# A change to a kernel

A Trainium2 kernel in raw Bass. Each change is traced through the code before it is run; then its result is given, and at the end why.

## The inputs

The reference program's inputs, by name, type and shape:

~~~text
x: float32 [3125, 256]
src: int32 [50000]
dst: int32 [50000]
L0_gnn_W1: float32 [3, 256, 256]
L0_gnn_b1: float32 [3, 256]
L0_gnn_W2: float32 [3, 256, 256]
L0_gnn_b2: float32 [3, 256]
L0_gnn_eps: float32 [3]
L0_gnn_gamma: float32 [3, 256]
L0_gnn_beta: float32 [3, 256]
L0_mix_w_qkv: float32 [256, 768]
L0_mix_b_qkv: float32 [768]
L0_mix_norm_g: float32 [256]
L0_mix_norm_b: float32 [256]
L0_mix_w_fc1: float32 [256, 768]
L0_mix_b_fc1: float32 [768]
L0_mix_w_fc2: float32 [768, 256]
L0_mix_b_fc2: float32 [256]
L0_ffn_router_w: float32 [8, 256]
L0_ffn_w1: float32 [8, 256, 256]
L0_ffn_b1: float32 [8, 256]
L0_ffn_w2: float32 [8, 256, 256]
L0_ffn_b2: float32 [8, 256]
~~~

## The kernel

This version passes the check below. Parts that the changes do not touch are left out, as marked.

~~~python
import math
import concourse.bass as bass
from concourse import mybir
from contextlib import ExitStack
def pipelined(eng, steps, count, unroll=2, head=2):
    lag = max(l for l, _ in steps)
    start = -(-(lag + head) // unroll) * unroll
    end = count // unroll * unroll
    def peeled(i):
        for l, fn in steps:
            if 0 <= i - l < count:
                fn(i - l, (i - l) % unroll, (i - l) // unroll)
# ... lines 13 to 23 left out
TOKEN_GROUPS = [14, 11]
def units_of(tiles):
# ... lines 26 to 32 stand in the diff
    fp16 = mybir.dt.float16
    fp8 = mybir.dt.float8e4
# ... lines 35 to 37 left out
    N, D = x.shape
    E = src.shape[0]
    L = gW1.shape[0]
    X = router_w.shape[0]
    F = w_fc1.shape[1]
    P = 125
    NT = N // P
    KD = D // 128
    KF = F // 128
    HD = 64
    ET = E // P
    CH = 4 * P
    NC = -(-N // CH)
    EPS = 1e-5
    KW = 17
    WIN = 128 * KW
# ... lines 54 to 57 left out
    assert NT * P == N and ET * P == E and NT == 4 * (NG - 1) + 1 and L == 3
    GROUPS = [(sum(TOKEN_GROUPS[:g]), n) for g, n in enumerate(TOKEN_GROUPS)]
    UNITS = [units_of(n) for n in TOKEN_GROUPS]
    group_of = [g for g, n in enumerate(TOKEN_GROUPS) for _ in range(n)]
    unit_base = [sum(UNITS[:g]) for g in range(len(GROUPS))]
# ... lines 63 to 69 stand in the diff
        def sb(name, shape, dt=fp32):
            return ctx.enter_context(nc.sbuf_tensor(name, shape, dt))
        def sem(name):
            return ctx.enter_context(nc.semaphore(name))
        def sems(name, n=2):
            return [ctx.enter_context(nc.semaphore(f"{name}{i}")) for i in range(n)]
        TABLE = -(-NT * NT * P // 4)
        HS = NT * D
        ident = sb("ident", [128, 128])
        zT = sb("zT", [128, KD, N])
        HsA = sb("HsA", [P, NT, 2, D], fp16)
# ... lines 81 to 88 stand in the diff
            def take(parts, *shape, dt=fp32):
                n = 1
                for d in shape:
                    n *= d
                words = n if dt in (fp32, i32) else (n + 1) // 2
                v = area[0:parts, where[0]:where[0] + words]
                where[0] += words
                assert where[0] <= end, (where, end)
                if dt != fp32:
                    v = v.bitcast(dt)[:, 0:n]
                if len(shape) == 2:
                    v = v.rearrange("p (a b) -> p a b", a=shape[0])
                if len(shape) == 3:
                    v = v.rearrange("p (a b c) -> p a b c", a=shape[0], b=shape[1])
                return v
            return take
        take = carve(small)
        eps8 = take(128, L)
        half = take(128, 1)
        st = take(P, 4, 6)
        mv = take(P, NT, 2)
# ... lines 110 to 118 stand in the diff
        rkcol = take(128, 1)
        badcol = take(128, 1)
        bad_f = take(1, 2)
# ... lines 122 to 137 stand in the diff
        tTt = take(128, 3, KD, P)
        W1 = take(128, KD, D)
        W2 = take(128, KD, D)
        b2bc = take(P, D)
        gabc = take(P, D)
# ... lines 143 to 151 stand in the diff
        rank8 = take(P, X)
# ... lines 153 to 160 stand in the diff
        below_q = zT[0:1, 1, 4 * TM:4 * TM + QM * X].rearrange("p (q x) -> p q x", x=X)
        free = 4 * TM + QM * X
# ... lines 163 to 168 stand in the diff
        gT = take(128, 2, KF, P)
        wqkv = take(128, KD, 3 * D)
# ... lines 171 to 194 left out
        base = take(P, 2, D)
# ... lines 196 to 215 left out
        take = carve(tokens, 0, 20 * D)
# ... lines 217 to 231 left out
        take = carve(arena, TABLE + 19 * D)
        OH = take(128, 2, (KW + 1) * NI, dt=fp16)
# ... lines 234 to 248 stand in the diff
        onehot = take(P, 2, N)
        s_lg, s_a, s_b, s_o1, s_o2 = take(P, X), take(P, X), take(P, X), take(P, X), take(P, X)
        s_col = take(P, 9)
        take = carve(rows_area)
        iota_n = take(P, N)
        rows = take(P, 2, D)
        src_sb = take(P, ET, dt=i32)
        dst_sb = take(P, ET, dt=i32)
# ... lines 257 to 259 left out
        bank = [ctx.enter_context(nc.psum_tensor(f"bank{i}", [128, 512], fp32)) for i in range(8)]
        s_const, s_clear, s_wld, s_eps = sem("s_const"), sem("s_clear"), sem("s_wld"), sem("s_eps")
        v_own, a_own, p_own = sem("v_own"), sem("a_own"), sem("p_own")
        x_ld, xn_st = sems("x_ld", 4), sem("xn_st")
        s_mv, s_rs, s_xn = sem("s_mv"), sem("s_rs"), sem("s_xn")
        s_xT, s_zT, s_G, s_hi, s_lo = sem("s_xT"), sem("s_zT"), sem("s_G"), sem("s_hi"), sem("s_lo")
        f_pe, f_dve, f_act = sem("f_pe"), sem("f_dve"), sem("f_act")
        w_ld, w_pool, w_dve, w_pe, w_win = sem("w_ld"), sem("w_pool"), sem("w_dve"), sem("w_pe"), sem("w_win")
        m_st, m_xf, m_xb, m_pre = sem("m_st"), sem("m_xf"), sem("m_xb"), sem("m_pre")
        m_mv, m_rs, m_hm, m_res, m_hT, m_hTs = sem("m_mv"), sem("m_rs"), sem("m_hm"), sem("m_res"), sem("m_hT"), sem("m_hTs")
        m_f1, m_g, m_f2, m_out = sem("m_f1"), sem("m_g"), sem("m_f2"), sem("m_out")
        b_oh, b_s4, b_ov, b_rank, b_x, b_rk, b_rkd, b_or = (sem("b_oh"), sem("b_s4"), sem("b_ov"), sem("b_rank"), sem("b_x"),
                                                            sem("b_rk"), sem("b_rkd"), sem("b_or"))
        b_v, b_vs, b_g, b_tab, b_ev, b_max = sem("b_v"), sem("b_vs"), sem("b_g"), sem("b_tab"), sem("b_ev"), sem("b_max")
        d_first, a_first, d_mm, a_add = sem("d_first"), sem("a_first"), sem("d_mm"), sem("a_add")
        l_w, l_m1, l_re, l_m2, l_pre, l_hb = sem("l_w"), sem("l_m1"), sem("l_re"), sem("l_m2"), sem("l_pre"), sem("l_hb")
        l_mv, l_rs, l_be, l_h, l_hi, l_lo = sem("l_mv"), sem("l_rs"), sem("l_be"), sem("l_h"), sem("l_hi"), sem("l_lo")
        l_hT, l_zT, l_xh = sem("l_hT"), sem("l_zT"), sem("l_xh")
# ... lines 278 to 289 stand in the diff
        q_go, q_mlp, q_moe = sem("q_go"), sem("q_mlp"), sem("q_moe")
        q_w, q_z, q_tab, q_iota, q_idx, q_oh, q_mm, q_add = (sem("q_w"), sem("q_z"), sem("q_tab"), sem("q_iota"), sem("q_idx"),
                                                             sem("q_oh"), sem("q_mm"), sem("q_add"))
        q_row = sems("q_row")
        past = {e.engine: sem(f"past_{n}") for n, e in (('sp', nc.sync), ('pe', nc.tensor), ('dve', nc.vector),
# ... lines 295 to 297 left out
        DENSE = 8 * NC - 8
        AT = [0, NT + 6, NT + 6 + DENSE]
        FIRST = [[t + 9 for t in range(NT)]] + [[AT[l] + (8 + t if t < 8 else min(4 + 8 * (t // 4) + t % 4, DENSE))
                                                 for t in range(NT)] for l in (1, 2)]
        UNIT_AT = AT[2] + DENSE + 2
        UNITS_A_TURN = 1
        TURNS = FIRST[2][NT - 1] + 7
        def due(l, turn):
            return [t for t in range(NT) if FIRST[l][t] == turn]
        def units_due(turn):
            if turn < UNIT_AT:
                return []
            first = (turn - UNIT_AT) * UNITS_A_TURN
            return list(range(first, first + UNITS_A_TURN)) if turn < TURNS - 1 else list(range(first, NUNIT + 4))
# ... lines 312 to 322 left out
        def tile_cols(t, n=1):
            return slice(t * P, (t + n) * P)
# ... lines 325 to 336 left out
        def unit_rows(areas, q):
            at = q - unit_base[unit_group[q]]
            return areas[unit_group[q]][at * 128:(at + 1) * 128, :]
        def group_end(t):
            g = group_of[t]
            return g if t == GROUPS[g][0] + GROUPS[g][1] - 1 else None
        def own(eng, s):
            count, at = [0], {}
            def mark(i, k=None):
                count[0] += 1
                at[k] = count[0]
                i.then_inc(s, 1)
                if k is None:
                    eng.wait_ge(s, count[0])
            def after(k):
                eng.wait_ge(s, at[k])
            return mark, after
        T_WIN = 2
# ... lines 355 to 361 stand in the diff
        @block.sync
        def _(sp):
            sp.dma_start(eps8[:, 0:L], geps.rearrange("(a l) -> a l", a=1).broadcast_to([128, L])).then_inc(s_eps, 16)
            def load_x(first, count, nth):
                rows = x[first * P:(first + count) * P, :].rearrange("(t p) d -> p t d", p=P)
                for r in (slice(0, WIDE), slice(WIDE, P)):
                    sp.dma_start(x_all[r, first:first + count, :], rows[r, :, :]).then_inc(x_ld[nth], 16)
# ... lines 369 to 384 left out
            sp.dma_start(bf2[:, :], b_fc2.rearrange("(a n) -> a n", a=1).broadcast_to([P, D])).then_inc(s_wld, 16)
            sp.wait_ge(w_pool, 1)
            sp.dma_start(dst_next[0:P - 1, :], dst[ET:E].rearrange("(p t) -> p t", t=ET)[:, 0:1]).then_inc(w_ld, 16)
            def layer_weights(l):
# ... lines 389 to 397 left out
                sp.dma_start(b2bc[:, :], gb2[l:l + 1, :].broadcast_to([P, D])).then_inc(l_w, 16)
# ... lines 399 to 403 left out
                sp.dma_start(gabc[:, :], ggamma[l:l + 1, :].broadcast_to([P, D])).then_inc(l_w, 16)
                sp.dma_start(bebc[:, :], gbeta[l:l + 1, :].broadcast_to([P, D])).then_inc(l_w, 16)
            for c in range(5):
                sp.wait_ge(s_xn, 5 * c + 5)
                sp.dma_start(h_dram[5 * c * P:5 * (c + 1) * P, :].rearrange("(t p) d -> p t d", p=P),
                             hrow[:, 5 * c:5 * c + 5, 0:D]).then_inc(xn_st, 16)
            layer_weights(0)
            sp.wait_ge(w_dve, 2)
            for j in range(NT):
                at = sp.value_load(start_i[0:1, j:j + 1], min_val=0, max_val=E - WIN)
                sp.dma_start(wsrc[:, j * KW:(j + 1) * KW], src[bass.ds(at, WIN)].rearrange("(p k) -> p k", p=128)).then_inc(w_win, 16)
                sp.dma_start(wdst[:, j * KW:(j + 1) * KW], dst[bass.ds(at, WIN)].rearrange("(p k) -> p k", p=128)).then_inc(w_win, 16)
            def mix_rows(area, first, n):
                return area[first * P:(first + n) * P, :].rearrange("(t p) d -> p t d", p=P)
# ... lines 418 to 427 stand in the diff
            sp.wait_ge(b_max, 1)
            sp.wait_ge(b_vs, NT)
            sp.wait_ge(m_st, 16 * 5)
            for c in range(5):
                sp.dma_start(x_all[:, 5 * c:5 * c + 5, :], mix_rows(acc_dram, 5 * c, 5)).then_inc(t_mix, 16)
            layer_weights(1)
            layer_weights(2)
            def load_expert(e, s):
                at = X - 1 - e
                sp.dma_start(wall[:, at, 0:2 * D].rearrange("p (k d) -> p k d", k=KD),
                             e_w1[e, :, :].rearrange("(k p) d -> p k d", p=128)).then_inc(s, 16)
                sp.dma_start(wall[:, at, 2 * D:4 * D].rearrange("p (k d) -> p k d", k=KD),
                             e_w2[e, :, :].rearrange("(k p) d -> p k d", p=128)).then_inc(s, 16)
                for k in range(KD):
                    sp.dma_start(wall[:, at, 4 * D + k:4 * D + k + 1],
                                 e_b1[e, k * 128:(k + 1) * 128].rearrange("(p a) -> p a", a=1)).then_inc(s, 16)
            sp.wait_ge(d_mm, KD * NC)
            for e in range(X - LATE):
                load_expert(e, e_w)
            sp.wait_ge(d_mm, 2 * KD * NC)
            for e in range(X - LATE, X):
                load_expert(e, e_late)
            for e in range(X):
                sp.dma_start(b2all[:, X - 1 - e, :], e_b2_rows[e:e + 1, :].broadcast_to([128, D])).then_inc(e_b2, 16)
            def load_unit(q):
                g = unit_group[q]
                if q == unit_base[g]:
# ... lines 455 to 472 stand in the diff
            with sp.If(slow):
                sp.sem_inc(q_go, 1)
# ... lines 475 to 477 left out
                for l in range(L):
                    if l:
                        sp.wait_ge(q_mlp, l * NT * SM * 16 + 16)
                    with sp.Fori(0, NT) as t:
                        sp.wait_ge(q_z, (l * NT + t) * 48 + 16)
                        alone(sp)
                        sp.dma_start(hin[:, :], h_dram[rows_of(t), :]).then_inc(q_z, 16)
# ... lines 485 to 513 left out
        def _(pe):
# ... lines 515 to 640 left out
            def first_sums(t, g):
                end = t == NT - 1
                w, at = (1, t) if end else (2, t - t % 2)
# ... lines 644 to 737 left out
            def token_ranks(g):
                first, n = GROUPS[g]
# ... lines 740 to 892 left out
        def _(dve):
            v = nc.vector
            mark, after = own(dve, v_own)
# ... lines 896 to 1103 left out
            def first_add(t):
                end = t == NT - 1
                w, at = (1, t) if end else (2, t - t % 2)
# ... lines 1107 to 1162 left out
            def token_constants():
                dve.wait_ge(g_bad, 1)
                for e in range(X):
                    v.memset(rank8[:, e:e + 1], float(X - e))
# ... lines 1167 to 1170 left out
                dve.wait_ge(r_const, 1)
            def x2(t):
# ... lines 1173 to 1188 stand in the diff
                lg = logits[:, first:first + n, :]
                r8 = by_row(rank8, n)
# ... lines 1191 to 1200 left out
                step(v.tensor_tensor(a, a, r8, ALU.mult))
                step(v.reduce_max(top[3], a, AX.X))
# ... lines 1203 to 1208 stand in the diff
                a, b, o1, o2 = [r[:, 0:n, :] for r in rt]
                total = bank[4][0:P, n * X:n * X + X]
                tiles, cum, begin = te[:, 1, :], te[:, 2, :], te[:, 3, :]
                step(v.tensor_scalar(te[:, 0, :], total, 63.5, 1.0 / 128, ALU.add, ALU.mult))
                step(v.tensor_scalar(te[:, 0, :], te[:, 0, :], MAGIC, None, ALU.add))
                step(v.tensor_scalar(tiles, te[:, 0, :], MAGIC, None, ALU.subtract))
                step(v.tensor_tensor(pre8[:, :, :], tri8[:, :, :], by_row(tiles, X), ALU.mult))
                step(v.reduce_sum(cum, pre8[:, :, :], AX.X))
                step(v.tensor_tensor(begin, cum, tiles, ALU.subtract))
# ... lines 1218 to 1223 left out
                v.tensor_copy(pos[:, :, first:first + n], posf[:, :, first:first + n]).then_inc(r_pos, 1)
# ... lines 1225 to 1231 left out
                v.tensor_copy(units[0:1, g, 0:Q], q_e).then_inc(u_map, 1)
            slot = {}
            def unit_w(q):
                g = unit_group[q]
                if q == unit_base[g]:
                    dve.wait_ge(u_map, g + 1)
                if q == 0:
                    dve.wait_ge(e_w, 16 * 4 * (X - LATE))
                    dve.wait_ge(d_mm, 2 * KD * NC)
                if q == 1:
                    dve.wait_ge(e_late, 16 * 4 * LATE)
                if q >= 3:
# ... lines 1244 to 1259 stand in the diff
                r = slice(first, first + n)
                dve.wait_ge(r_p, g + 1)
                step(v.tensor_scalar(wrec[:, r], expd[:, r], 1.0, None, ALU.add))
                step(v.reciprocal(wts[:, 0, r], wrec[:, r]))
                step(v.tensor_tensor(wts[:, 1, r], expd[:, r], wts[:, 0, r], ALU.mult))
            def combine(t):
                if t == GROUPS[group_of[t]][0]:
# ... lines 1267 to 1278 stand in the diff
            for turn in range(TURNS):
                j, t0 = turn, turn - 3
# ... lines 1281 to 1335 left out
                if 0 <= turn - AT[1] - 1 < 20:
                    for k in range(2 * (turn - AT[1] - 1) + 1, 2 * (turn - AT[1] - 1) + 3):
                        if k * WORDS < TABLE:
# ... lines 1339 to 1343 left out
                for t in due(2, turn - 5):
                    if group_end(t) is not None:
                        choose(group_end(t))
# ... lines 1347 to 1352 stand in the diff
                    if 0 <= q - 2 < NUNIT:
                        unit_y(q - 2)
                        combine_beside(q - 2)
            for t in range(GROUPS[1][0], NT):
                combine(t)
            slow = dve.value_load(bad[0:1, 0:1], min_val=0, max_val=1)
            with dve.If(slow):
                dve.sem_inc(q_go, 1)
                dve.wait_ge(q_go, 5)
                for l in range(L):
                    with dve.Fori(0, NT) as t:
                        dve.wait_ge(q_z, ((l * NT + t) * 3 + 2) * 16 + 16)
                        alone(dve)
                        v.tensor_copy(zT[:, :, rows_of(t)], bank[0][:, 0:KD * P].rearrange("p (k n) -> p k n", k=KD)).then_inc(q_z, 16)
# ... lines 1367 to 1371 left out
                    for f in range(KD):
                        def one(t, s, turn):
                            if not (isinstance(t, int) and t < 2):
                                dve.wait_ge(q_mm, (l * KD + f) * ET + t - 1)
                            v.tensor_scalar(onehot[:, s, :], iota_n, dst_f[:, bass.ds(t, 1)], 0.125, ALU.is_equal, ALU.mult).then_inc(q_oh, 1)
# ... lines 1377 to 1427 left out
        def _(act):
            a = nc.scalar
            mark, after = own(act, a_own)
# ... lines 1431 to 1441 left out
            for b in range(KD):
                for hh in range(2):
                    r = slice(hh * HD, (hh + 1) * HD)
                    i = a.activation(attn[r, b, r], bank[7][r, b * 128 + hh * HD:b * 128 + (hh + 1) * HD], ACT.Exp,
                                     bias=amax[r, b:b + 1], scale=float(HD) ** -0.5, accum_out=asum[r, b:b + 1])
# ... lines 1447 to 1452 left out
            def mix_gelu(t):
# ... lines 1454 to 1456 left out
                for m in range(KF):
                    i = a.activation(gT[:, t % 2, m, :], bank[4 + 2 * (t % 2) + m // 4][:, tile_cols(m % 4)], ACT.Gelu,
                                     bias=b1p[:, m:m + 1])
# ... lines 1460 to 1480 left out
            def evict(j, g):
# ... lines 1482 to 1484 left out
                a.activation(table[:, j, 4 * g:4 * g + w, :].rearrange("p i d -> p (i d)"),
                             bank[2 + n % 2][0:P, 0:w * P], ACT.Copy, scale=0.125, saturate=False).then_inc(b_ev, 1)
            def relu1(l, t):
# ... lines 1488 to 1492 left out
                for m in range(KD):
                    i = a.activation(tTs[:, n % 2, m, :], bank[6][:, tile_cols(m)], ACT.Relu, bias=b1c[:, m:m + 1], scale=8.0)
                i.then_inc(l_re, 1)
            def normed(t):
                act.wait_ge(l_rs, t + 1)
                a.activation(pre[:, t % 2, :], pre[:, t % 2, :], ACT.Identity, bias=nb[:, t % 2:t % 2 + 1],
                             scale=rs[:, t:t + 1]).then_inc(l_xh, 1)
# ... lines 1500 to 1505 stand in the diff
            def z_next(l, t):
                n = l * NT + t
                act.wait_ge(l_hT, n + 1)
                a.activation(zT[:, :, tile_cols(t)], bank[7 if l == 0 else 5][:, 0:KD * P].rearrange("p (k n) -> p k n", k=KD), ACT.Copy).then_inc(l_zT, 1)
# ... lines 1510 to 1514 left out
            def tok_lgs(t):
                act.wait_ge(t_lg, t + 1)
# ... lines 1517 to 1522 stand in the diff
                    act.wait_ge(u_m1, q - 1)
                a.activation(xT[:, q % 2, :, :].rearrange("p k n -> p (k n)"), bank[0][:, 0:KD * 128], ACT.Copy).then_inc(u_xT, 1)
            def unit_g(q):
# ... lines 1526 to 1528 left out
                for m in range(KD):
                    i = a.activation(gTe[:, q % 2, m, :], bank[1 + q % 2][:, m * 128:(m + 1) * 128], ACT.Gelu,
                                     bias=wcur[:, q % 3, 4 * D + m:4 * D + m + 1])
                i.then_inc(u_g, 1)
            for turn in range(TURNS):
# ... lines 1534 to 1559 left out
                for q in units_due(turn):
                    if q < NUNIT:
# ... lines 1562 to 1567 stand in the diff
                act.sem_inc(q_go, 1)
                act.wait_ge(q_go, 5)
                for l in range(L):
                    act.wait_ge(q_w, WL * (l + 1))
                    with act.Fori(0, NT) as t:
                        act.wait_ge(q_mlp, ((l * NT + t) * SM + 2) * 16 + 16)
                        for m in range(KD):
                            i = a.activation(tTs[:, 0, m, :], bank[0][:, tile_cols(m)], ACT.Relu, bias=b1c[:, m:m + 1], scale=8.0)
# ... lines 1576 to 1578 left out
                with act.Fori(0, NT) as t:
                    act.wait_ge(q_moe, (t * SX + 10) * 16 + 16)
                    a.activation(tTs[:, 0, :, :].rearrange("p k n -> p (k n)"), bank[0][:, 0:KD * P], ACT.Copy).then_inc(q_moe, 16)
                    for e in range(X):
                        act.wait_ge(q_moe, (t * SX + 32 + 5 * e) * 16 + 16)
                        for m in range(KD):
                            i = a.activation(tTs[:, 1, m, :], bank[0][:, tile_cols(m)], ACT.Gelu,
                                             bias=wall[:, X - 1 - e, 4 * D + m:4 * D + m + 1])
                        i.then_inc(q_moe, 16)
        @block.gpsimd
        def _(pool):
            g = nc.gpsimd
            mark, after = own(pool, p_own)
# ... lines 1592 to 1595 left out
            g.affine_select(out=ident[:, :], in_=ident[:, :], compare_op=ALU.not_equal, fill=1.0, base=0,
                            pattern=[[-1, 128]], channel_multiplier=1).then_inc(s_const, 1)
            pool.wait_ge(s_const, 5)
            def rsqrt(r, e, m):
                mark(g.tensor_scalar(e, m, EPS, None, ALU.add))
                return g.tensor_tensor(r, e, half[0:P, :], ALU.pow)
# ... lines 1602 to 1607 stand in the diff
            for t in range(NT):
                norm_rs(t)
# ... lines 1610 to 1620 left out
            def mix_rs(t):
                pool.wait_ge(m_mv, t + 1)
                rsqrt(rs[:, t:t + 1], ve[:, t:t + 1], mv[:, t, 1:2]).then_inc(m_rs, 1)
            def mix_res(t):
                pool.wait_ge(m_pre, t + 1)
                after(("r1", t))
                g.tensor_tensor(x_all[:, t, :], x_all[:, t, :], mpre[:, t % 2, :], ALU.add).then_inc(m_res, 1)
# ... lines 1628 to 1644 left out
            g.affine_select(out=tri[:, :], in_=tri[:, :], compare_op=ALU.is_gt, fill=0.0, base=0,
                            pattern=[[1, 128]], channel_multiplier=-1).then_inc(w_pool, 1)
            pool.wait_ge(w_pool, 3)
            step = mark
            def hb(l, t):
# ... lines 1650 to 1653 left out
                g.tensor_tensor(hrow[:, t, 0:D], hrow[:, t, 0:D], b2bc[:, :], ALU.add).then_inc(l_hb, 1)
            def ln_rs(l, t):
                n = l * NT + t
                pool.wait_ge(l_mv, n + 1)
                rsqrt(rs[:, t:t + 1], ve[:, t:t + 1], mv[:, t, 1:2]).then_inc(l_rs, 1)
# ... lines 1659 to 1666 left out
            def h_low(l, t):
                n = l * NT + t
                pool.wait_ge(l_hi, n + 1)
                Hs = hs_of(l + 1)
                g.tensor_tensor(Hs[:, t, 1, :], hrow[:, t, 0:D], Hs[:, t, 0, :], ALU.subtract).then_inc(l_lo, 1)
# ... lines 1672 to 1680 stand in the diff
                pool.wait_ge(s_clear, 3)
                g.affine_select(out=trie[:, :], in_=trie[:, :], compare_op=ALU.is_gt, fill=0.0, base=0,
                                pattern=[[1, 128]], channel_multiplier=-1).then_inc(r_pool, 1)
                pool.wait_ge(r_pool, 1)
            def second_weight(n):
                first, tiles = GROUPS[n]
                pool.wait_ge(r_d, n + 1)
                g.tensor_tensor(expd[:, first:first + tiles], euler[:, 0:tiles], lead[:, first:first + tiles], ALU.pow).then_inc(r_p, 1)
            def scatter(t, k):
                n = group_of[t]
                if t == 0 and k == 0:
                    pool.wait_ge(u_fill, 16 * NFILL)
                if t == GROUPS[n][0] and k == 0:
# ... lines 1694 to 1718 stand in the diff
                for t in due(0, turn - 1):
                    ln_first(t)
# ... lines 1721 to 1736 left out
                    token_constants()
                if turn == first_end + 6:
# ... lines 1739 to 1752 stand in the diff
                pool.sem_inc(q_go, 1)
                pool.wait_ge(q_go, 5)
                pool.dma_start(src_sb[:, :], src.rearrange("(p t) -> p t", p=P)).then_inc(q_tab, 16)
                pool.dma_start(dst_sb[:, :], dst.rearrange("(p t) -> p t", p=P)).then_inc(q_tab, 16)
                g.iota(iota_n, pattern=[[1, N]], base=0, channel_multiplier=0,
                       allow_small_or_imprecise_dtypes=True).then_inc(q_iota, 1)
                pool.wait_ge(q_tab, 32)
                for l in range(L):
                    pool.wait_ge(q_z, (l + 1) * NT * 48 + 16)
                    for f in range(KD):
                        def edge_rows(t, s, turn):
# ... lines 1764 to 1766 left out
                            g.tensor_copy(idx[:, s:s + 1], src_sb[:, bass.ds(t, 1)]).then_inc(q_idx, 1)
                            pool.wait_ge(q_idx, (l * KD + f) * ET + t + 1)
                            alone(pool)
                            g.indirect_dma_start(out=rows[:, s, :], out_offset=None, in_=h_dram,
                                                 in_offset=bass.IndirectOffsetOnAxis(ap=idx[:, s:s + 1], axis=0)).then_inc(q_row[s], 16)
# ... lines 1772 to 1790 left out
def kernel(**inputs):
# ... lines 1792 to 1796 left out
    arrays, args = {}, []
    for name in _INS:
        a = _np.ascontiguousarray(inputs[name])
        arrays[f"in_{name}"] = a
        args.append(nc.dram_tensor(f"in_{name}", a.shape, _mybir.dt.from_np(a.dtype), kind="ExternalInput").ap())
    shape = tuple(inputs['x'].shape)
    fp32 = _mybir.dt.float32
# ... lines 1804 to 1812 stand in the diff
~~~

## The check

Each version is built for the chip and then run in the instruction-level simulator with its race detector on. The run must end, and the outputs must be finite and agree with the reference within bounds. A version can fail by a data race, a semaphore race, a deadlock, NaN or inf, wrong values, a read of memory that it has not written, or a refusal by the build. The simulator fills memory that was never written with NaN and refuses most reads of bytes that still belong to an earlier tile. The race detector takes semaphore waits and drains, with what follows from them, as order. Queue order serves between TensorE's matmuls and transposes, except in the row-tile case below; on another engine it does not order a compute instruction's write after an earlier compute instruction's read, whatever the distance. It also counts as data races, when nothing orders them, two engines on one PSUM bank and 32-partition quadrant, reads included; two matmuls from different row tiles of one tiling mode into one bank and quadrant; and two Pool instructions in which different Q7 cores both read or both write the same 16 partitions, the cores being counted from each operand's start partition. A wait on an engine's compute instruction covers its earlier compute instructions. Most reads of SBUF or PSUM bytes last written under another tensor's name are refused, padding included.

## Change 1, to the kernel above

~~~diff
--- before.py
+++ after.py
@@ -26,7 +26,7 @@
     return (2 * tiles * P_TOK + N_EXP * 127) // 128
 def graph_block_kernel(nc, x, src, dst, gW1, gb1, gW2, gb2, geps, ggamma, gbeta,
                        w_qkv, b_qkv, norm_g, norm_b, w_fc1, b_fc1, w_fc2, b_fc2,
-                       router_w, e_w1, e_b1, e_w2, e_b2_rows, out, h_dram, acc_dram, xs_drams, ys_drams):
+                       router_w, e_w1, e_b1, e_w2, e_b2_rows, out, h_dram, acc_dram, xs_drams, y_dram):
     fp32 = mybir.dt.float32
     i32 = mybir.dt.int32
     u8 = mybir.dt.uint8
@@ -63,7 +63,7 @@
     unit_group = [g for g, n in enumerate(UNITS) for _ in range(n)]
     NUNIT = sum(UNITS)
     UW = 4 * D + KD
-    XS = 6
+    XS, YS = 6, 12
     ctx = ExitStack()
     with ctx:
         ctx.enter_context(nc.allow_non_contiguous_dma(reason="biases as columns, a few hundred elements"))
@@ -81,8 +81,8 @@
         arena = sb("arena", [128, TABLE + HS])
         rows_area = sb("rows_area", [128, NT * (D + 1)])
         tokens = sb("tokens", [128, NT * D])
-        work = sb("work", [128, 4348])
-        small = sb("small", [128, 330])
+        work = sb("work", [128, 4104])
+        small = sb("small", [128, 325])
         def carve(area, at=0, end=None):
             where = [at]
             end = area.shape[1] if end is None else end
@@ -110,9 +110,9 @@
         ve = take(P, NT)
         rs = take(P, NT)
         st2 = take(P, 2, 6)
-        mv2 = take(P, 2, 2)
+        mv2 = take(P, NT, 2)
         ve2 = take(P, 2)
-        rs2 = take(P, 2)
+        rs2 = take(P, NT)
         nb = take(P, 2)
         b1c = take(128, KD)
         sorted_ok = take(1, 1)
@@ -122,16 +122,13 @@
         bad = take(1, 1, dt=i32)
         rwT = take(128, KD, X)
         euler = take(P, max(TOKEN_GROUPS))
-        lead = take(P, NT)
-        expd = take(P, NT)
-        wrec = take(P, NT)
         hrow = rows_area[0:P, :].rearrange("p (t d) -> p t d", t=NT)
         table8 = arena[0:P, 0:TABLE].bitcast(fp8)
         table = table8[:, 0:NT * NT * P].rearrange("p (j i d) -> p j i d", j=NT, i=NT)
         table_words = arena[0:P, 0:TABLE].bitcast(i32)
         HsB = arena[0:P, TABLE:TABLE + HS].bitcast(fp16).rearrange("p (t a d) -> p t a d", t=NT, a=2)
+        tok = hrow
         x_all = tokens[0:P, :].rearrange("p (t d) -> p t d", t=NT)
-        tok = x_all
         take = carve(work)
         pre = take(P, 2, D)
         tTs = take(128, 2, KD, P)
@@ -143,9 +140,6 @@
         bebc = take(P, D)
         folded = carve(work, 3554)(P, 489, dt=i32)
         logits = take(P, NT, X)
-        wts = take(P, 2, NT)
-        posf = take(P, 2, NT)
-        pos = take(P, 2, NT, dt=i32)
         picks = take(P, NT * X, dt=fp16)
         trie = take(128, 128, dt=fp16)
         ones_e = take(128, 128, dt=fp16)
@@ -153,8 +147,6 @@
         tri8 = take(P, X, X)
         QM = max(UNITS)
         iota_q = take(1, QM)
-        unit_e = take(1, QM)
-        units = take(1, len(GROUPS), QM, dt=i32)
         TM = max(TOKEN_GROUPS)
         rt = [zT[0:P, 0, k * TM * X:(k + 1) * TM * X].rearrange("p (t x) -> p t x", x=X) for k in range(4)]
         tops = zT[0:P, 1, 0:4 * TM].rearrange("p (a t) -> p a t", a=4)
@@ -163,6 +155,17 @@
         pre8 = zT[0:P, 1, free:free + X * X].rearrange("p (a x) -> p a x", a=X)
         te = zT[0:P, 1, free + X * X:free + X * X + 4 * X].rearrange("p (a x) -> p a x", a=4)
         assert 4 * TM * X <= 4 * P and free + X * X + 4 * X <= 4 * P
+        take = carve(zT[:, 0, 4 * P:8 * P])
+        lead = take(P, NT)
+        expd = take(P, NT)
+        wrec = take(P, NT)
+        wts = take(P, 2, NT)
+        posf = take(P, 2, NT)
+        pos = take(P, 2, NT, dt=i32)
+        unit_e = take(1, QM)
+        units = take(1, len(GROUPS), QM, dt=i32)
+        c0 = take(P, NT)
+        c1 = take(P, NT)
         take = carve(arena)
         ones_row = take(1, 128)
         hmT = take(128, 2, KD, P)
@@ -234,15 +237,17 @@
         S2 = take(128, (KW + 2) * NI, dt=fp16)
         S4 = take(128, 2, KW * NI, dt=fp16)
         OHR = take(128, KW, NI, dt=fp16)
+        zeros = carve(arena, TABLE)(128, D + 1)
         WALL = TABLE + HS - X * UW
         wall = arena[:, WALL:].rearrange("p (x w) -> p x w", x=X)
         LATE = -(-(TABLE - WALL) // UW)
         take = carve(arena, 0, WALL)
-        xs = take(128, XS, D)
+        xs = take(128, XS, D + 1)
         xT = take(128, 2, KD, 128)
         gTe = take(128, 2, KD, 128)
         wcur = take(128, 3, UW)
-        ys = take(128, XS, D)
+        ys = take(128, YS, D)
+        to = take(128, YS, dt=i32)
         yg = take(P, 4, 2, D)
         b2all = take(128, X, D)
         take = carve(tokens)
@@ -278,12 +283,14 @@
         g_col, g_row, g_bad = sem("g_col"), sem("g_row"), sem("g_bad")
         t_mix, t_mv, t_rs, t_t, t_T = sem("t_mix"), sem("t_mv"), sem("t_rs"), sem("t_t"), sem("t_T")
         t_Ts, t_lg, t_lgs, t_acc = sem("t_Ts"), sem("t_lg"), sem("t_lgs"), sem("t_acc")
+        t_c = sem("t_c")
         r_const, r_pool, r_M, r_d, r_p, r_rk, r_pos = (sem("r_const"), sem("r_pool"), sem("r_M"), sem("r_d"), sem("r_p"),
                                                       sem("r_rk"), sem("r_pos"))
         u_fill, u_map, u_sc = sem("u_fill"), sem("u_map"), sems("u_sc")
+        u_zero, u_to = sem("u_zero"), sem("u_to")
         e_w, e_late, e_rw = sem("e_w"), sem("e_late"), sem("e_rw")
         e_b2 = sem("e_b2")
-        u_ld, u_st = sems("u_ld", XS), sems("u_st", XS)
+        u_ld, u_st = sems("u_ld", XS), sems("u_st", YS)
         u_T, u_xT, u_w, u_m1, u_g, u_m2, u_y = (sem("u_T"), sem("u_xT"), sem("u_w"), sem("u_m1"), sem("u_g"), sem("u_m2"),
                                                 sem("u_y"))
         y_ld, y_acc, x_out = sems("y_ld", 4), sem("y_acc"), sem("x_out")
@@ -355,7 +362,7 @@
         NW = 9
         WL = 6 * 16
         WIDE = 120
-        NFILL = sum(-(-a.shape[0] // N) for a in xs_drams)
+        NFILL = len(GROUPS)
         LWN = L * NT
         SM, SX = 14, 32 + 5 * X
         block = ctx.enter_context(nc.Block())
@@ -418,10 +425,10 @@
             for c in range(5):
                 sp.wait_ge(m_out, 5 * c + 5)
                 sp.dma_start(mix_rows(acc_dram, 5 * c, 5), x_all[:, 5 * c:5 * c + 5, :]).then_inc(m_st, 16)
+            sp.wait_ge(u_zero, 1)
             for area in xs_drams:
-                for r in range(0, area.shape[0], N):
-                    w = min(N, area.shape[0] - r)
-                    sp.dma_start(area[r:r + w, :], x[0:w, :]).then_inc(u_fill, 16)
+                sp.dma_start(area.rearrange("(q p) d -> p q d", p=128),
+                             zeros.rearrange("p (a d) -> p a d", a=1).broadcast_to([128, area.shape[0] // 128, D + 1])).then_inc(u_fill, 16)
             for k in range(KD):
                 sp.dma_start(rwT[:, k, :], router_w[:, k * 128:(k + 1) * 128].rearrange("e p -> p e")).then_inc(e_rw, 16)
             sp.wait_ge(b_tab, NT * NG)
@@ -455,18 +462,34 @@
                     sp.wait_ge(u_sc[g], 32 * GROUPS[g][1])
                 if q >= XS:
                     sp.wait_ge(u_T, q - XS + 1)
+                    sp.wait_ge(u_to, q - XS + 1)
                 sp.dma_start(xs[:, q % XS, :], unit_rows(xs_drams, q)).then_inc(u_ld[q % XS], 16)
-            def store_unit(q):
-                sp.wait_ge(u_y, q + 1)
-                sp.dma_start(unit_rows(ys_drams, q), ys[:, q % XS, :]).then_inc(u_st[q % XS], 16)
-            for i in range(NUNIT + XS + 2):
-                if i - XS - 2 >= 0:
-                    store_unit(i - XS - 2)
-                if i < NUNIT:
-                    load_unit(i)
-            for t in range(NT):
+            y_rows = y_dram[1:1 + 2 * N, :].rearrange("(k n) d -> n k d", k=2)
+            def load_results(t):
+                g = group_of[t]
+                if t == GROUPS[g][0]:
+                    for i in range(YS):
+                        last = unit_base[g] + UNITS[g] - 1
+                        sp.wait_ge(u_st[i], 16 * ((last - i) // YS + 1))
+                if t >= 4:
+                    sp.wait_ge(y_acc, t - 3)
+                for r in (slice(0, WIDE), slice(WIDE, P)):
+                    sp.dma_start(yg[r, t % 4, :, :], y_rows[t * P + r.start:t * P + r.stop, :, :]).then_inc(y_ld[t % 4], 16)
+            def store_out(t):
                 sp.wait_ge(y_acc, t + 1)
-                sp.dma_start(out[tile_cols(t), :], hrow[:, t, 0:D]).then_inc(x_out, 16)
+                sp.dma_start(out[tile_cols(t), :], x_all[:, t, :]).then_inc(x_out, 16)
+            beside = {}
+            for t in range(GROUPS[0][1]):
+                beside.setdefault(unit_base[1] + 8 + t * (UNITS[1] - 8) // GROUPS[0][1], []).append(t)
+            for q in range(NUNIT):
+                load_unit(q)
+                for t in beside.get(q, []):
+                    load_results(t)
+            for t in range(GROUPS[1][0], NT):
+                load_results(t)
+                store_out(t - GROUPS[1][0])
+            for t in range(GROUPS[1][1], NT):
+                store_out(t)
             sp.wait_ge(g_bad, 1)
             slow = sp.value_load(bad[0:1, 0:1], min_val=0, max_val=1)
             sp.wait_ge(x_out, 16 * NT)
@@ -1173,16 +1196,14 @@
                 n = 2 * NT + t
                 dve.wait_ge(l_h, n + 1)
                 dve.wait_ge(t_mix, 16 * 5)
-                step(v.tensor_tensor(hrow[:, t, 0:D], hrow[:, t, 0:D], tok[:, t, :], ALU.add))
+                step(v.tensor_tensor(x_all[:, t, :], hrow[:, t, 0:D], x_all[:, t, :], ALU.add))
                 if t >= 2:
                     dve.wait_ge(t_mv, t - 1)
-                step(v.bn_stats(st2[:, t % 2, :], hrow[:, t, 0:D]))
-                if t >= 2:
-                    dve.wait_ge(t_t, t - 1)
-                v.bn_aggr(mv2[:, t % 2, :], st2[:, t % 2, :]).then_inc(t_mv, 1)
+                step(v.bn_stats(st2[:, t % 2, :], x_all[:, t, :]))
+                v.bn_aggr(mv2[:, t, :], st2[:, t % 2, :]).then_inc(t_mv, 1)
             def tok_n(t):
                 dve.wait_ge(t_rs, t + 1)
-                v.tensor_scalar(tok[:, t, :], hrow[:, t, 0:D], mv2[:, t % 2, 0:1], rs2[:, t % 2:t % 2 + 1], ALU.subtract, ALU.mult).then_inc(t_t, 1)
+                v.tensor_scalar(tok[:, t, 0:D], x_all[:, t, :], mv2[:, t, 0:1], rs2[:, t:t + 1], ALU.subtract, ALU.mult).then_inc(t_t, 1)
             def choose(g):
                 first, n = GROUPS[g]
                 dve.wait_ge(t_lgs, first + n)
@@ -1203,6 +1224,11 @@
                 step(v.tensor_tensor(o2, a, by_tile(top[3], n), ALU.is_equal))
                 v.tensor_tensor(picks[:, first * X:(first + n) * X].rearrange("p (t x) -> p t x", x=X), o1, o2, ALU.add).then_inc(r_M, 1)
                 v.tensor_tensor(lead[:, first:first + n], top[1], top[0], ALU.subtract).then_inc(r_d, 1)
+            def add_token(g):
+                first, n = GROUPS[g]
+                r = slice(first, first + n)
+                v.scalar_tensor_tensor(c0[:, r], mv2[:, r, 0:1].rearrange("p t a -> p (t a)"), -1.0, rs2[:, r], ALU.mult, ALU.mult)
+                v.tensor_scalar(c1[:, r], rs2[:, r], 1.0, None, ALU.add).then_inc(t_c, 1)
             def place(g):
                 first, n = GROUPS[g]
                 dve.wait_ge(r_rk, g + 1)
@@ -1244,16 +1270,22 @@
                     dve.wait_ge(u_m2, q - 2)
                     dve.wait_ge(u_g, q - 2)
                 slot[q] = dve.value_load(units[0:1, g, q - unit_base[g]:q - unit_base[g] + 1], min_val=0, max_val=X - 1)
+                dve.wait_ge(u_ld[q % XS], 16 * (q // XS + 1))
+                if q >= YS:
+                    dve.wait_ge(u_st[q % YS], 16 * (q // YS))
+                elif q == 0:
+                    dve.wait_ge(a_add, 2 * NC * KD)
+                v.tensor_copy(to[:, q % YS:q % YS + 1], xs[:, q % XS, D:D + 1]).then_inc(u_to, 1)
                 alone(dve)
                 v.tensor_copy(wcur[:, q % 3, :], wall[:, bass.ds(slot[q], 1), :].rearrange("p a w -> p (a w)")).then_inc(u_w, 1)
             def unit_y(q):
                 dve.wait_ge(u_m2, q + 1)
                 if q == 0:
                     dve.wait_ge(e_b2, 16 * X)
-                if q >= XS:
-                    dve.wait_ge(u_st[q % XS], 16 * (q // XS))
+                if q >= YS:
+                    dve.wait_ge(u_st[q % YS], 16 * (q // YS))
                 alone(dve)
-                v.tensor_tensor(ys[:, q % XS, :], bank[(3, 7)[q % 2]][:, 0:D],
+                v.tensor_tensor(ys[:, q % YS, :], bank[(3, 7)[q % 2]][:, 0:D],
                                 b2all[:, bass.ds(slot[q], 1), :].rearrange("p a d -> p (a d)"), ALU.add).then_inc(u_y, 1)
             def weights(g):
                 first, n = GROUPS[g]
@@ -1267,12 +1299,12 @@
                     weights(group_of[t])
                 dve.wait_ge(y_ld[t % 4], 32 * (t // 4 + 1))
                 dve.wait_ge(t_acc, t + 1)
-                acc = hrow[:, t, 0:D]
+                acc = x_all[:, t, :]
                 step(v.scalar_tensor_tensor(acc, yg[:, t % 4, 0, :], wts[:, 0, t:t + 1], acc, ALU.mult, ALU.add))
                 v.scalar_tensor_tensor(acc, yg[:, t % 4, 1, :], wts[:, 1, t:t + 1], acc, ALU.mult, ALU.add).then_inc(y_acc, 1)
             def combine_beside(q):
                 first, n = GROUPS[0]
-                at, room = q - unit_base[1] - 5, UNITS[1] - 5
+                at, room = q - unit_base[1] - 10, UNITS[1] - 10
                 for i in range(n):
                     if i * room // n == at:
                         combine(first + i)
@@ -1347,6 +1379,7 @@
                 for t in due(2, turn - 6):
                     if group_end(t) is not None:
                         place(group_end(t))
+                        add_token(group_end(t))
                 for q in units_due(turn):
                     if q < NUNIT:
                         unit_w(q)
@@ -1500,6 +1533,8 @@
             def relu2(l, t):
                 n = l * NT + t
                 act.wait_ge(l_be, n + 1)
+                if n == 0:
+                    act.wait_ge(u_fill, 16 * NFILL)
                 a.activation(hrow[:, t, 0:D], pre[:, n % 2, :], ACT.Relu).then_inc(l_h, 1)
                 if l < 2:
                     a.activation(hs_of(l + 1)[:, t, 0, :], pre[:, n % 2, :], ACT.Relu).then_inc(l_hi, 1)
@@ -1517,6 +1552,9 @@
                 if t == 0:
                     act.wait_ge(r_const, 1)
                 a.activation(logits[:, t, :], bank[5][0:P, 0:X], ACT.Copy).then_inc(t_lgs, 1)
+            def tok_acc(t):
+                act.wait_ge(t_c, group_of[t] + 1)
+                a.activation(x_all[:, t, :], x_all[:, t, :], ACT.Identity, bias=c0[:, t:t + 1], scale=c1[:, t:t + 1]).then_inc(t_acc, 1)
             def unit_xT(q):
                 act.wait_ge(u_T, q + 1)
                 if q >= 2:
@@ -1562,6 +1600,9 @@
                         unit_xT(q)
                     if 0 <= q - 1 < NUNIT:
                         unit_g(q - 1)
+                    for t in (2 * q - 20, 2 * q - 19):
+                        if 0 <= t < NT:
+                            tok_acc(t)
             act.wait_ge(g_bad, 1)
             slow = act.value_load(bad[0:1, 0:1], min_val=0, max_val=1)
             with act.If(slow):
@@ -1602,6 +1643,7 @@
             def norm_rs(t):
                 pool.wait_ge(s_mv, t + 1)
                 rsqrt(rs[:, t:t + 1], ve[:, t:t + 1], mv[:, t, 1:2]).then_inc(s_rs, 1)
+            g.memset(zeros, 0.0).then_inc(u_zero, 1)
             g.memset(dst_next[:, :], N).then_inc(w_pool, 1)
             g.iota(wbase[:, :].rearrange("p (j k) -> p j k", k=KW), pattern=[[P, NT], [0, KW]], base=0, channel_multiplier=0,
                    allow_small_or_imprecise_dtypes=True).then_inc(w_pool, 1)
@@ -1672,9 +1714,10 @@
             def tok_rs(t):
                 pool.wait_ge(t_mv, t + 1)
                 s = t % 2
-                rsqrt(rs2[:, s:s + 1], ve2[:, s:s + 1], mv2[:, s, 1:2]).then_inc(t_rs, 1)
+                rsqrt(rs2[:, t:t + 1], ve2[:, s:s + 1], mv2[:, t, 1:2]).then_inc(t_rs, 1)
             def token_constants():
                 pool.wait_ge(g_bad, 1)
+                g.iota(hrow[:, :, D:D + 1], pattern=[[P, NT], [0, 1]], base=1, channel_multiplier=1, allow_small_or_imprecise_dtypes=True)
                 g.memset(euler[:, :], math.e)
                 g.iota(iota_q[:, :], pattern=[[1, QM]], base=0, channel_multiplier=0, allow_small_or_imprecise_dtypes=True)
                 g.memset(trie[:, :], 1.0).then_inc(s_clear, 1)
@@ -1694,25 +1737,23 @@
                     pool.wait_ge(r_pos, n + 1)
                 g.indirect_dma_start(out=xs_drams[n], out_offset=bass.IndirectOffsetOnAxis(ap=pos[:, k, t:t + 1], axis=0),
                                      in_=tok[:, t, :], in_offset=None).then_inc(u_sc[n], 16)
-            def tok_acc(t):
-                pool.wait_ge(t_t, t + 1)
-                g.tensor_tensor(hrow[:, t, 0:D], hrow[:, t, 0:D], tok[:, t, :], ALU.add).then_inc(t_acc, 1)
-            def gather(t):
-                n = group_of[t]
-                if t == GROUPS[n][0]:
-                    for s in range(XS):
-                        last = unit_base[n] + UNITS[n] - 1
-                        pool.wait_ge(u_st[s], 16 * ((last - s) // XS + 1))
-                if t >= 4:
-                    pool.wait_ge(y_acc, t - 3)
-                for k in range(2):
-                    g.indirect_dma_start(out=yg[:, t % 4, k, :], out_offset=None, in_=ys_drams[n],
-                                         in_offset=bass.IndirectOffsetOnAxis(ap=pos[:, k, t:t + 1], axis=0)).then_inc(y_ld[t % 4], 16)
-            waiting = [(t, k) for t in range(GROUPS[0][1]) for k in range(2)]
+            def unit_out(q):
+                pool.wait_ge(u_y, q + 1)
+                g.indirect_dma_start(out=y_dram, out_offset=bass.IndirectOffsetOnAxis(ap=to[:, q % YS:q % YS + 1], axis=0),
+                                     in_=ys[:, q % YS, :], in_offset=None).then_inc(u_st[q % YS], 16)
+            def second_place(n):
+                first, tiles = GROUPS[n]
+                pool.wait_ge(u_sc[n], 16 * tiles)
+                ids = tok[:, first:first + tiles, D:D + 1]
+                mark(g.tensor_scalar(ids, ids, float(N), None, ALU.add))
+            out_units = 0
+            waiting = [(t, k) for k in range(2) for t in range(GROUPS[0][1])]
             first_end = FIRST[2][GROUPS[0][1] - 1]
             def some_scatters(n, turn):
                 if turn > first_end + 6:
                     for t, k in waiting[:n]:
+                        if (t, k) == (0, 1):
+                            second_place(0)
                         scatter(t, k)
                     del waiting[:n]
             for turn in range(TURNS):
@@ -1739,14 +1780,25 @@
                     second_weight(0)
                 if turn == UNIT_AT - 1:
                     some_scatters(len(waiting), turn)
+                if turn < TURNS - 1:
+                    for q in units_due(turn):
+                        if q >= 3:
+                            unit_out(q - 3)
+                            out_units += 1
             second_weight(1)
-            for t in range(GROUPS[1][0], NT):
-                for k in range(2):
-                    scatter(t, k)
-            for t in range(NT):
-                tok_acc(t)
-            for t in range(NT):
-                gather(t)
+            second = [(t, k) for k in range(2) for t in range(GROUPS[1][0], NT)]
+            for n, (t, k) in enumerate(second):
+                if n == GROUPS[1][1]:
+                    for q in range(2):
+                        unit_out(out_units)
+                        out_units += 1
+                    second_place(1)
+                scatter(t, k)
+                if n % 2:
+                    unit_out(out_units)
+                    out_units += 1
+            for q in range(out_units, NUNIT):
+                unit_out(q)
             pool.wait_ge(g_bad, 1)
             slow = pool.value_load(bad[0:1, 0:1], min_val=0, max_val=1)
             with pool.If(slow):
@@ -1804,9 +1856,9 @@
     args.append(nc.dram_tensor("out_x", shape, fp32, kind="ExternalOutput").ap())
     args.append(nc.dram_tensor("h_rows", shape, fp32, kind="Internal").ap())
     args.append(nc.dram_tensor("acc_rows", shape, fp32, kind="Internal").ap())
-    for name in ("xs", "ys"):
-        args.append([nc.dram_tensor(f"{name}_rows{g}", (128 * units_of(n), shape[1]), fp32, kind="Internal").ap()
-                     for g, n in enumerate(TOKEN_GROUPS)])
+    args.append([nc.dram_tensor(f"xs_rows{g}", (128 * units_of(n), shape[1] + 1), fp32, kind="Internal").ap()
+                 for g, n in enumerate(TOKEN_GROUPS)])
+    args.append(nc.dram_tensor("y_rows", (1 + 2 * shape[0], shape[1]), fp32, kind="Internal").ap())
     graph_block_kernel(nc, *args)
     r = _run(nc, [arrays], core_ids=[0])
     return r.results[0]["out_x"]
~~~

### Trace

1. Hunks in order.
- Signature: `ys_drams` becomes one `y_dram`; `YS = 12`.
- `work` shrinks to 4104 and `small` to 325. `mv2` and `rs2` get one entry per tile.
- `lead`, `expd`, `wrec`, `wts`, `posf`, `pos`, `unit_e`, `units` and the new `c0`, `c1` go into `zT[:, 0, 4 * P:8 * P]`. `tok` aliases `hrow`, with column D as an id.
- `zeros` at arena TABLE. `xs` rows D+1 wide, `ys` 12 slots, `to` new.
- Semaphores `t_c`, `u_zero`, `u_to`; `u_st` has 12; `NFILL = 2`.
- SP: fill from `zeros`, `load_unit` waits `u_to`, and `load_results` and `store_out` are new.
- DVE: `x2` and `tok_n` swap buffers, `add_token` is new, `unit_w` copies `to`, `combine` works on `x_all`.
- ACT: a wait on `u_fill` in `relu2`, and `tok_acc`. Pool: `zeros`, an iota of ids, `unit_out`, `second_place`; the gathers are removed.
- Host: DRAM shapes.

2. Sizes. NT is 25 and N is 3125. The bias columns and `KD * P` in one bank agree with D = 256, KD = 2. With X = 8 (the head constants are left out), units are (3500+1016)//128 = 35 and (2750+1016)//128 = 29, so NUNIT = 64. `work` loses 50+50+50+35+70 = 255 words, against a cut of 244. `small` gains 46+23 and loses 75, net -6 against -5. The zT carve needs 75+50+50+50+35+70+50 = 380 of 500 words. In the arena, WALL = 19532+6400-8208 = 17724, and xs 1542, xT 512, gTe 512, wcur 3078, ys 3072, to 12, yg 2048, b2all 2048 sum to 12824. All fit.

3. Is `zT[:, 0, 500:1000]` free when `choose(0)` writes `lead`? These columns are tiles 4 to 7, due in layer 2 at turns 91 to 94. `choose(0)` follows tile 13 (turn 108) by five turns and waits `dve.wait_ge(t_lgs, first + n)`, downstream of PE's earlier work. `z_next` is called only for layers 0 and 1. The passing `rt` uses columns 0 to 448 under the same wait. The PE lines are left out, but nothing printed touches the range later except the slow path, after `q_go`.

4. `zeros`: Pool memsets 128 x 257 words, SP waits `u_zero` and reads them, and HsB tile 0 plus one word of tile 1 lie on the same bytes. The first printed writer is `relu2` with n = 0, behind `act.wait_ge(u_fill, 16 * NFILL)`; two DMAs give 32. Could that wait close a cycle? SP issues the fill after all of `m_out`. The mix works in `tokens` and the low arena, which table building reuses, so the mix precedes the layer turns. Carves on lines 171 to 215 are left out, so whether one spills past TABLE cannot be seen.

5. Ids: the iota gives 1 + 125t + p, i.e. 1 to 3125. It has no increment of its own, but the later memset on Pool increments `s_clear`, and `pool.wait_ge(s_clear, 3)` covers earlier Pool instructions. The DMA source `tok[:, t, :]` is then fully written: columns 0:D by `tok_n`, ahead of `r_pos` on DVE. `second_place(0)` waits 16*14 on `u_sc[0]` when exactly the 14 first-place scatters have been issued, so the count is full and no partial completion can fill it. `mark` waits before the second scatters read. The second ids run 3126 to 6250; `y_dram` has 6251 rows.

6. `tok_n` now overwrites `hrow`, which `x2` read. That `x2` op is a `step`, which waits. The DVE wait on `t_t` before `bn_aggr` is gone; it protected `mv2` slots that no longer recur. Did it also guard `ve2[s]`, still of two slots? In `rsqrt` the `mark` of tile t+1 waits on a Pool instruction later than tile t's pow, so tile t's read is finished before tile t+2 writes.

7. `add_token`: mv2 was written by DVE, but the `t_rs` wait in `tok_n` comes back through Pool from `t_mv`. The result x(1+rs) - m*rs equals x + normalised x. ACT waits `t_c`, incremented by the later of the two ops. `tok_acc` at q = 10 takes tiles 0 and 1, at q = 17 tiles 14 and 15, at q = 22 tile 24; the last turn runs q up to 67, so all 25 occur. `combine` waits `t_acc`.

8. Unit ring. `to` is written after `u_ld`, and for q >= 12 after `u_st[q % YS]` has the count of unit q-12. `unit_out(q)` waits `u_y`, later on DVE than `u_to`, so both ys and to are ready. SP's reload of xs waits `u_T` and `u_to` at q-5. The first `to` write waits `d_mm` and `a_add`; the increments of `a_add` are on left-out lines, so reaching 2*NC*KD rests on its pairing with `d_mm`.

9. Deadlock by Pool order? TURNS = 134 and UNIT_AT = 129. Turn 132 gives `unit_out(0)`, whose `u_y` comes from DVE turn 131. The group 1 loop of 22 scatters interleaves 11+2 outputs, reaching unit 13, all below 35, so none needs group 1's scatters. `r_pos` 2 comes from `place(1)` in turn 133, ahead of DVE's units 4 and on. `unit_w(12)` needs unit 0's output, already issued.

10. Deadlock on SP? `load_results(0)` follows `load_unit(43)` and needs outputs to unit 34, available after DVE iteration 36. Load 4 at q = 49 needs `combine(0)`, at DVE iteration 47. Load 13 at q = 62 needs `combine(9)`, at iteration 59. Each needed combine lies at an iteration whose unit has already been loaded. The tail: load 24 needs `y_acc` 21, from combine 20, whose load is earlier. `store_out` covers 0 to 10, then 11 to 24.

11. Is `y_dram` raced? Reads take rows 1 onward, and group 0's rows are complete after the `u_st` waits while group 1's units write other rows. Every row read is some token's result. Padding rows have id 0, so several unordered outputs can land on row 0, also twice within one DMA. The Trainium skill says duplicates keep one writer's data and that DMAs are unordered. Row 0 is never read, so no value depends on it. Whether the detector counts such dynamic rows is not shown; overlapping scatters into one DRAM tensor are already in flight in the passing version, though on distinct rows.

12. Weighing. No certain fault is found. The riskiest new access is `unit_out`'s scatter into shared row 0, closed for values by `y_rows = y_dram[1:1 + 2 * N, :]` but not ordered by any wait. A reported race there is the main possible failure, then an unseen user of `zeros`' bytes. The forecast is a pass with that reservation.

Verdict before the run: it passes the check (chance of passing: 66 in 100).

### Result

The version failed with a data race.

~~~text
RaceCondition: Single-core race (core 0)
WRITE(y_rows) without proper synchronization with prior op WRITE(y_rows) that updates u_st3 to 16, but this WRITE only waited on u_st3 >= 0. Both are SDMA packets (numbered per (queue, engine) ring, over the whole run, in the order their producers registered them): prior is packet #37 on SWDGE queue 0 (qPoolDynamic) engine 15; current is packets on SWDGE queue 0 (qPoolDynamic) engines 14,15 (#46 on engine 0): one is a single packet on engine 15 and the other is sprayed over several engines, of which that one is not known to move, alone, the bytes both touch, so no ring position is credited. Re [cut]
Prior Instruction I-20248 :  PL DMACopy out=[dt.float32@y_rows_set:[[256, 6251], [1, 256]]] in=[dt.float32@arena_set+6412:[[25932, 128], [1, 256]], dt.int32@arena_set+8719:[[25932, 128], [1, 1]], R[Pool_last_index_20246]] queue=qPoolDynamic mode=Copy oob_is_err=True cce_op=AluOpType.bypass single_packet=False ant_dge_precooked=False  update:S[u_st3]+=16
Current Instruction I-20279 :  PL DMACopy out=[dt.float32@y_rows_set:[[256, 6251], [1, 256]]] in=[dt.float32@arena_set+7436:[[25932, 128], [1, 256]], dt.int32@arena_set+8723:[[25932, 128], [1, 1]], R[Pool_last_index_20277]] queue=qPoolDynamic mode=Copy oob_is_err=True cce_op=AluOpType.bypass single_packet=False ant_dge_precooked=False  update:S[u_st7]+=16
~~~

## Trying a fix

Steps 11 and 12 named it: padding id 0. Prior I-20248 (`u_st3`) and current I-20279 (`u_st7`) are `unit_out(3)` and `unit_out(7)`, both likely writing row 0 of `y_rows`, without order. The message is cut. Padding needs a row per unit and partition, also unique within a DMA.

~~~diff
--- before.py
+++ after.py
@@ -83,5 +83,5 @@
         tokens = sb("tokens", [128, NT * D])
         work = sb("work", [128, 4104])
-        small = sb("small", [128, 325])
+        small = sb("small", [128, 326])
         def carve(area, at=0, end=None):
             where = [at]
@@ -120,4 +120,5 @@
         badcol = take(128, 1)
         bad_f = take(1, 2)
+        pad_row = take(128, 1)
         bad = take(1, 1, dt=i32)
         rwT = take(128, KD, X)
@@ -465,5 +466,5 @@
                     sp.wait_ge(u_to, q - XS + 1)
                 sp.dma_start(xs[:, q % XS, :], unit_rows(xs_drams, q)).then_inc(u_ld[q % XS], 16)
-            y_rows = y_dram[1:1 + 2 * N, :].rearrange("(k n) d -> n k d", k=2)
+            y_rows = y_dram[128 * NUNIT:128 * NUNIT + 2 * N, :].rearrange("(k n) d -> n k d", k=2)
             def load_results(t):
                 g = group_of[t]
@@ -1276,5 +1277,7 @@
                 elif q == 0:
                     dve.wait_ge(a_add, 2 * NC * KD)
-                v.tensor_copy(to[:, q % YS:q % YS + 1], xs[:, q % XS, D:D + 1]).then_inc(u_to, 1)
+                row = xs[:, q % XS, D:D + 1]
+                step(v.scalar_tensor_tensor(row, pad_row[:, :], float(128 * q), row, ALU.add, ALU.max))
+                v.tensor_copy(to[:, q % YS:q % YS + 1], row).then_inc(u_to, 1)
                 alone(dve)
                 v.tensor_copy(wcur[:, q % 3, :], wall[:, bass.ds(slot[q], 1), :].rearrange("p a w -> p (a w)")).then_inc(u_w, 1)
@@ -1718,5 +1721,6 @@
             def token_constants():
                 pool.wait_ge(g_bad, 1)
-                g.iota(hrow[:, :, D:D + 1], pattern=[[P, NT], [0, 1]], base=1, channel_multiplier=1, allow_small_or_imprecise_dtypes=True)
+                g.iota(hrow[:, :, D:D + 1], pattern=[[P, NT], [0, 1]], base=128 * NUNIT, channel_multiplier=1, allow_small_or_imprecise_dtypes=True)
+                g.iota(pad_row[:, :], pattern=[[0, 1]], base=0, channel_multiplier=1, allow_small_or_imprecise_dtypes=True)
                 g.memset(euler[:, :], math.e)
                 g.iota(iota_q[:, :], pattern=[[1, QM]], base=0, channel_multiplier=0, allow_small_or_imprecise_dtypes=True)
@@ -1859,5 +1863,6 @@
     args.append([nc.dram_tensor(f"xs_rows{g}", (128 * units_of(n), shape[1] + 1), fp32, kind="Internal").ap()
                  for g, n in enumerate(TOKEN_GROUPS)])
-    args.append(nc.dram_tensor("y_rows", (1 + 2 * shape[0], shape[1]), fp32, kind="Internal").ap())
+    pad_rows = 128 * sum(units_of(n) for n in TOKEN_GROUPS)
+    args.append(nc.dram_tensor("y_rows", (pad_rows + 2 * shape[0], shape[1]), fp32, kind="Internal").ap())
     graph_block_kernel(nc, *args)
     r = _run(nc, [arrays], core_ids=[0])
~~~

Padding of unit q on partition p goes to row 128q + p, and token rows start at `128 * NUNIT`, so no two writes of `y_dram` share a row. The new column costs one word of `small` and is ordered before DVE through `s_clear`, the scatters and `u_ld`. The in-place update touches only column D of `xs`. The main risk is a later fault in the tail that the early stop hid. Chance of passing: 77 in 100.

The patched version passed the check.

The pass bears out the shared padding row as the reported race; the patched version was not run on a chip. This is a cure: no row of `y_dram` has two writers. "Padding needs a row per unit and partition" is too strong, since a wait between the DMAs would order the two that the message names as well; such a wait does not order two writes of one DMA to a repeated row, which the message does not report. It gives up one word of `small`, a larger `y_dram` (14442 rows) and one more DVE operation a unit. That no PE read of `xs` takes in column D, which the in-place update now writes, rests on left-out lines.

## Why change 1 failed

The check's rule decides: two writes to the same memory that nothing orders are a race, read or not. The DMA page of the Trainium skill agrees that one queue does not order them. Before the change, `store_unit` wrote each unit to its own rows, so no two stores shared one. Only the checker objects: `y_rows` never reads row 0, so whichever writer lands changes no output (chip not run).

The trace in hindsight. Step 11 reached the place: "several unordered outputs can land on row 0". It then let "Row 0 is never read" and "Whether the detector counts such dynamic rows is not shown" weigh against a failure. The first answers whether values are wrong, while the check asks whether two accesses to the same memory are ordered, and no reader is needed for that. The second treated a data-dependent row as possibly exempt, though the check as stated exempts none.

The likeness to the passing scatters was no support either, as the step itself noted: distinct `pos` rows protected those, and distinct token ids protect the real rows of `y_rows`. Step 12 then said "No certain fault is found", although `pool.wait_ge(u_y, q + 1)` was the only wait in `unit_out`, and the allowance `N_EXP * 127` in `units_of` shows that padding was to be expected. Its "not ordered by any wait" is too wide: `unit_y(q)` waits for the store of unit q - 12 before it raises `u_y`, so only scatters fewer than 12 units apart are unordered, as those of units 3 and 7 are.

The message's addresses confirm the arena sums in step 2 from `xs` up to `to`. The patched version passed with the waits of steps 9 and 10 unchanged.

To carry over. When a change scatters padding to one dump row, check whether two such DMAs can be in flight together: unordered writes to one row fail this race check even if nobody reads the row, so give each padding row its own destination, or wait between the DMAs, which still leaves a row repeated within one DMA unordered.
